# TensorE issue order inside an attention step, and straight-line key-chunk turns on TensorE

A Trainium2 kernel in raw Bass, reviewed for correctness before it was run.

## The reference

~~~python
import numpy as np
import jax
import jax.numpy as jnp
def _softmax(x, axis=-1):
    return jax.nn.softmax(x, axis=axis)
def _gelu(x):
    return jax.nn.gelu(x, approximate=True)
def _silu(x):
    return jax.nn.silu(x)
def _sigmoid(x):
    return jax.nn.sigmoid(x)
def _layernorm(x, axis=-1, eps=1e-05):
    m = jnp.mean(x, axis=axis, keepdims=True)
    v = jnp.var(x, axis=axis, keepdims=True)
    return (x - m) / jnp.sqrt(v + eps)
def _scatter_add(tgt, idx, src, axis=0):
    return tgt.at[idx].add(src)
def _segment_sum(src, seg, n):
    return jax.ops.segment_sum(src, seg, n)
kernel_name = 'mk_prb_d1_jaxref_r4_e77f19'
def setup_inputs(seed: int=0):
    np.random.seed(seed)
    _w = jnp.asarray
    def _L0_attn_setup():
        import jax, jax.numpy as jnp
        import numpy as np
        EMBED_DIM = 256
        NUM_HEADS = 16
        HEAD_DIM = EMBED_DIM // NUM_HEADS
        B, T = (2, 512)
        key = jax.random.key(seed)
        kx, kqkv, kout = jax.random.split(key, 3)
        x = jax.random.normal(kx, (B, T, EMBED_DIM), dtype=jnp.float32)
        bound = 1.0 / np.sqrt(EMBED_DIM)
        w_qkv = jax.random.uniform(kqkv, (EMBED_DIM, 3 * EMBED_DIM), dtype=jnp.float32, minval=-bound, maxval=bound)
        w_out = jax.random.uniform(kout, (EMBED_DIM, EMBED_DIM), dtype=jnp.float32, minval=-bound, maxval=bound)
        return {'x': x, 'w_qkv': w_qkv, 'w_out': w_out}
    _L0_attn_in = _L0_attn_setup()
    def _L0_ffn_setup():
        import jax, jax.numpy as jnp
        import numpy as np
        B, T, D, R, E = (32, 256, 256, 64, 8)
        key = jax.random.key(seed)
        ks = jax.random.split(key, 12)
        inp = {}
        inp['x'] = jax.random.normal(ks[0], (B, T, D), dtype=jnp.float32)
        inp['base_W'] = jax.random.normal(ks[1], (D, D), dtype=jnp.float32) * (1.0 / np.sqrt(D))
        inp['base_b'] = jax.random.normal(ks[2], (D,), dtype=jnp.float32) * 0.01
        inp['disc_mu'] = jax.random.normal(ks[3], (E, D), dtype=jnp.float32) * 0.5
        inp['disc_sigma'] = jax.random.uniform(ks[4], (E, D), dtype=jnp.float32, minval=0.5, maxval=1.5)
        inp['down_W'] = jax.random.normal(ks[5], (E, D, R), dtype=jnp.float32) * (1.0 / np.sqrt(D))
        inp['down_b'] = jax.random.normal(ks[6], (E, R), dtype=jnp.float32) * 0.01
        inp['up_W'] = jax.random.normal(ks[7], (E, R, D), dtype=jnp.float32) * (1.0 / np.sqrt(R))
        inp['up_b'] = jax.random.normal(ks[8], (E, D), dtype=jnp.float32) * 0.01
        inp['conv_W'] = jax.random.normal(ks[9], (E, D, D), dtype=jnp.float32) * 0.02
        inp['conv_b'] = jax.random.normal(ks[10], (E, D), dtype=jnp.float32) * 0.01
        return inp
    _L0_ffn_in = _L0_ffn_setup()
    _d = {'L0_attn_x': _L0_attn_in['x'], 'L0_attn_w_qkv': _L0_attn_in['w_qkv'], 'L0_attn_w_out': _L0_attn_in['w_out'], 'L0_ffn_base_W': _L0_ffn_in['base_W'], 'L0_ffn_base_b': _L0_ffn_in['base_b'], 'L0_ffn_disc_mu': _L0_ffn_in['disc_mu'], 'L0_ffn_disc_sigma': _L0_ffn_in['disc_sigma'], 'L0_ffn_down_W': _L0_ffn_in['down_W'], 'L0_ffn_down_b': _L0_ffn_in['down_b'], 'L0_ffn_up_W': _L0_ffn_in['up_W'], 'L0_ffn_up_b': _L0_ffn_in['up_b'], 'L0_ffn_conv_W': _L0_ffn_in['conv_W'], 'L0_ffn_conv_b': _L0_ffn_in['conv_b']}
    _x0 = _d['L0_attn_x']
    _d['L0_attn_x'] = jax.random.normal(jax.random.fold_in(jax.random.key(seed), 1), (1, 4096, 256), dtype=_x0.dtype)
    del _x0
    return _d
def reference(L0_attn_x, L0_attn_w_qkv, L0_attn_w_out, L0_ffn_base_W, L0_ffn_base_b, L0_ffn_disc_mu, L0_ffn_disc_sigma, L0_ffn_down_W, L0_ffn_down_b, L0_ffn_up_W, L0_ffn_up_b, L0_ffn_conv_W, L0_ffn_conv_b):
    def _L0_attn_ref(x, w_qkv, w_out):
        import jax, jax.numpy as jnp
        import numpy as np
        EMBED_DIM = 256
        NUM_HEADS = 16
        HEAD_DIM = EMBED_DIM // NUM_HEADS
        B, T = (2, 512)
        Bx, Tx, C = x.shape
        qkv = x @ w_qkv
        q, k, v = jnp.split(qkv, 3, axis=-1)
        def split_heads(t):
            return t.reshape(Bx, Tx, NUM_HEADS, HEAD_DIM).transpose(0, 2, 1, 3)
        q, k, v = (split_heads(q), split_heads(k), split_heads(v))
        scale = 1.0 / jnp.sqrt(jnp.float32(HEAD_DIM))
        scores = jnp.einsum('bhqd,bhkd->bhqk', q, k) * scale
        causal = jnp.tril(jnp.ones((Tx, Tx), dtype=bool))
        scores = jnp.where(causal, scores, jnp.float32(-jnp.inf))
        weights = jax.nn.softmax(scores, axis=-1)
        out = jnp.einsum('bhqk,bhkd->bhqd', weights, v)
        out = out.transpose(0, 2, 1, 3).reshape(Bx, Tx, C)
        return out @ w_out
    def _L0_ffn_ref(x, base_W, base_b, disc_mu, disc_sigma, down_W, down_b, up_W, up_b, conv_W, conv_b):
        import jax, jax.numpy as jnp
        import numpy as np
        B, T, D, R, E = (32, 256, 256, 64, 8)
        base = jnp.einsum('btd,od->bto', x, base_W) + base_b
        m1 = x.mean(axis=1)
        m2 = (x * x).mean(axis=1)
        inv_var = 1.0 / (disc_sigma * disc_sigma)
        losses = (jnp.einsum('bd,ed->eb', m2, inv_var) - 2.0 * jnp.einsum('bd,ed->eb', m1, disc_mu * inv_var) + jnp.sum(disc_mu * disc_mu * inv_var, axis=1)[:, None]) / D
        idx = jnp.argmin(losses, axis=0)
        Wd, bd = (down_W[idx], down_b[idx])
        Wu, bu = (up_W[idx], up_b[idx])
        Wc, bc = (conv_W[idx], conv_b[idx])
        h = jax.nn.relu(jnp.einsum('btd,bdr->btr', x, Wd) + bd[:, None, :])
        a = jnp.einsum('btr,brd->btd', h, Wu) + bu[:, None, :]
        y = jnp.einsum('btd,bod->bto', a, Wc) + bc[:, None, :]
        return base + y
    x = L0_attn_x
    xn = _layernorm(x, axis=-1)
    x = x + _L0_attn_ref(xn, L0_attn_w_qkv, L0_attn_w_out) + _L0_ffn_ref(xn, L0_ffn_base_W, L0_ffn_base_b, L0_ffn_disc_mu, L0_ffn_disc_sigma, L0_ffn_down_W, L0_ffn_down_b, L0_ffn_up_W, L0_ffn_up_b, L0_ffn_conv_W, L0_ffn_conv_b)
    return x
_drawn_inputs = setup_inputs
def setup_inputs(seed=0):
    import zlib
    import numpy as np
    out = dict(_drawn_inputs(seed))
    spreads = {}
    factors = {'L0_attn_w_qkv': 4.749,
     'L0_attn_w_out': 4.699,
     'L0_ffn_base_b': 31.832,
     'L0_ffn_down_b': 177.226,
     'L0_ffn_up_b': 64.0,
     'L0_ffn_conv_b': 33.527}
    for name, (base, spread) in spreads.items():
        noise = np.random.default_rng([zlib.crc32(name.encode()), seed]).standard_normal(out[name].shape)
        drawn = base * np.exp(spread * noise) if base else spread * noise
        out[name] = jnp.asarray(drawn.astype(out[name].dtype))
    for name, factor in factors.items():
        out[name] = (out[name] * factor).astype(out[name].dtype)
    return out
~~~

## The kernel before

This version passed the check below.

Parts that the change does not touch are left out, as marked.

~~~python
import concourse.bass as bass
from concourse import mybir
from contextlib import ExitStack
F32 = mybir.dt.float32
BF16 = mybir.dt.bfloat16
U32 = mybir.dt.uint32
ACT = mybir.ActivationFunctionType
ALU = mybir.AluOpType
AX = mybir.AxisListType
T = 4096
C = 256
HEADS = 16
D = C // HEADS
E = 8
R = 64
P = 128
CH = 512
NCH = T // CH
NT = CH // P
J = 4
NG = HEADS // J
NP = NG // 2
EPS = 1e-5
NEG = -3.0e38
SCALE = 0.25
PRODUCTS = [(0, 0), (0, 1), (1, 0), (1, 1), (0, 2), (2, 0)]
SK = D * len(PRODUCTS)
MR = 3 * J
SM = SK + MR
DMA = 16
Q_COUNT = DMA * len(PRODUCTS)
K_COUNT = DMA * (len(PRODUCTS) + 1)
def micro(qc, g, pos=0):
    return 2 * NT * qc * (qc + 1) + g * (NT * (qc + 1)) + pos
def item(qc, g):
    return NG * qc + g
def wait(eng, sem, value):
    if not isinstance(value, int) or value > 0:
        eng.wait_ge(sem, value)
def wait_apart(eng, sem, value, true_sem, true_value):
    wait(eng, sem, value)
    eng.wait_ge(true_sem, true_value)
def layernorm_projections(nc, io, scratch, first_loads):
    parts_d, v_d, rest_d = scratch
    with ExitStack() as ctx:
        def sb(name, shape, dt=F32):
            return ctx.enter_context(nc.sbuf_tensor(name, shape, dt))
        def sem(name):
            return ctx.enter_context(nc.semaphore(name))
# ... lines 50 to 84 left out
        best = sb("best", [1, 8])
        index = sb("index", [1, 8], U32)
        wdown = sb("wdown", [P, 2, R])
        bdown = sb("bdown", [R, 1])
# ... lines 89 to 95 left out
        tp = ctx.enter_context(nc.psum_tensor("tp", [P, 2, CH], F32))
        qk_ps = ctx.enter_context(nc.psum_tensor("qk_ps", [P, 2, CH], F32))
        vb_ps = ctx.enter_context(nc.psum_tensor("vb_ps", [P, 4, CH], F32))
# ... lines 99 to 133 left out
        def chunks(eng, body, peeled=False):
# ... lines 135 to 139 left out
            body(1, 1)
            with eng.Fori(1, NCH // 2 - 1) as pair:
                body(pair * 2, 0)
                body(pair * 2 + 1, 1)
            body(NCH - 2, 0)
            body(NCH - 1, 1)
        def x_rows(c):
            return io["x"][c * CH:(c + 1) * CH, :].rearrange("(t p) n -> p t n", p=P)
        W_COUNT = 8
        @block.sync
        def _(sp):
# ... lines 151 to 164 left out
            sp.wait_ge(index_ready, 1)
            expert = sp.value_load(index[0:1, 0:1], min_val=0, max_val=E - 1)
            sp.dma_start(wdown[:, :, :].rearrange("p a b -> p (a b)"),
                         io["down_W"][bass.ds(expert * P, P), :]).then_inc(expert_in, DMA)
# ... lines 169 to 186 left out
        def _(act):
# ... lines 188 to 197 left out
            def take_transposed(c, par):
                for h in range(2):
                    act.wait_ge(tp_ready, c * 2 + (h + 1))
                    if not isinstance(c, int) or c >= 2:
                        act.wait_ge(base_ready, (c - 1) * NT)
                        act.wait_ge(xnT_ready, c - 1)
# ... lines 204 to 211 left out
            def body(c, par):
                if not isinstance(c, int) or c + 2 < NCH:
                    root(c + 2)
                if not isinstance(c, int) or c + 1 < NCH:
                    take_transposed(c + 1, 1 - par)
                for u in range(4):
# ... lines 218 to 220 left out
                for t in range(NT):
                    act.wait_ge(v_psum, c * NT + (t + 1))
                    if t == 0 and (not isinstance(c, int) or c >= 2):
                        act.wait_ge(v_out[par], (c - par) * (DMA // 2))
                    nc.scalar.activation(vst[:, par, :, t, :],
# ... lines 226 to 241 left out
        def _(dve):
# ... lines 243 to 247 left out
            LN_STEPS = 7
            def layernorm(c, par):
# ... lines 250 to 270 left out
                assert step[0] == LN_STEPS
                if not isinstance(c, int) or c >= 2:
                    dve.wait_ge(tp_ready, (c - 1) * 2)
                for t in range(NT):
# ... lines 275 to 313 left out
            def choose():
                dve.wait_ge(loss_ready, 1)
                link(v.tensor_scalar(nloss[:, :], tp[0:1, 0, 0:E], -1.0 / C, None, ALU.mult))
                link(v.max(best[:, :], nloss[:, :]))
                v.max_index(index[:, :], best[:, :], nloss[:, :]).then_inc(index_ready, 1)
            for c in range(NCH):
                body(c, c % 2)
# ... lines 321 to 343 left out
        def _(pe):
# ... lines 345 to 362 left out
            def body(c, par):
                if not isinstance(c, int) or c + 1 < NCH:
                    transpose(c + 1, 1 - par)
                else:
                    choose()
                pe.wait_ge(tp_copied, c * 2 + 2)
# ... lines 369 to 390 left out
                                        start=(h == 0), stop=(h == 1))
            last.then_inc(wuc_psum, 1)
            pe.wait_ge(xnT_ready, NCH)
            pe.wait_ge(v_staged, NCH * NT)
            pe.wait_ge(base_added, NCH * NT)
            pe.wait_ge(rest_ready, NCH * 4)
            pe.wait_ge(wuc_ready, 1)
            def hidden(c, par):
                wait(pe, h_ready, c - 1)
                for h in range(2):
                    last = nc.tensor.matmul(qk_ps[0:R, par, :], wdown[:, h, :],
                                            xnT[:, h, bass.ds(c * CH, CH)], start=(h == 0), stop=(h == 1))
                last.then_inc(h_psum, 1)
            def ffn(c, par):
                if not isinstance(c, int) or c + 1 < NCH:
                    hidden(c + 1, 1 - par)
                pe.wait_ge(h_ready, c + 1)
                for t in range(NT):
                    wait(pe, ffn_added, c * NT + (t - 3))
                    nc.tensor.matmul(vb_ps[:, t, 0:C], hT[:, par, t * P:(t + 1) * P], wuc[:, :],
                                     start=True, stop=True).then_inc(ffn_ready, 1)
            hidden(0, 0)
            chunks(pe, ffn)
class FirstLoads:
    def __init__(self, nc, ctx, io, scratch):
        def sb(name, shape, dt=F32):
            return ctx.enter_context(nc.sbuf_tensor(name, shape, dt))
        self.io, (self.parts_d, self.v_d, _) = io, scratch
        self.k_0 = sb("k_0", [P, HEADS * CH], BF16)
        self.q_st = sb("q_st", [P, NG * J * CH], BF16)
        self.v_buf = sb("v_buf", [P, 2 * NCH * NT * J * D])
        self.k_in, self.q_in, self.v_in = (ctx.enter_context(nc.semaphore(n)) for n in ("k_in", "q_in", "v_in"))
    def load_k(self, sp, c, into):
        wait(sp, self.k_in, c * K_COUNT)
        kv = into.rearrange("p (h t) -> p h t", h=HEADS)
        for n, (_, part) in enumerate(PRODUCTS):
            src = self.parts_d[(3 + part) * C:(4 + part) * C, c * CH:(c + 1) * CH]
            sp.dma_start(kv[n * D:(n + 1) * D], src.rearrange("(h d) t -> d h t", d=D)).then_inc(self.k_in, DMA)
        sp.dma_start(kv[SK:SM], self.io["head_rows"].rearrange("r (h t) -> r h t", h=HEADS))\
          .then_inc(self.k_in, DMA)
    def load_q(self, sp, n, qc, g):
        wait(sp, self.q_in, n * Q_COUNT)
        for r, (part, _) in enumerate(PRODUCTS):
            src = self.parts_d[part * C + g * J * D:part * C + (g + 1) * J * D, qc * CH:(qc + 1) * CH]
            sp.dma_start(self.q_st[r * D:(r + 1) * D, g * J * CH:(g + 1) * J * CH]
                         .rearrange("p (j t) -> p j t", j=J),
                         src.rearrange("(j d) t -> d j t", d=D)).then_inc(self.q_in, DMA)
    def load_v(self, sp, n, g, count):
        wait(sp, self.v_in, n * DMA)
        sp.dma_start(self.v_buf[:, (n % 2) * NCH * 256:(n % 2) * NCH * 256 + count * 256],
                     self.v_d[g * P:(g + 1) * P, 0:count * 256]).then_inc(self.v_in, DMA)
    def start(self, sp):
        self.load_k(sp, 0, self.k_0[:, :])
        for g in range(3):
            self.load_q(sp, g, 0, g)
        self.load_v(sp, 0, 0, 1)
def attention(nc, io, scratch, out, loads):
    parts_d, v_d, rest_d = scratch
    with ExitStack() as ctx:
        def sb(name, shape, dt=F32):
            return ctx.enter_context(nc.sbuf_tensor(name, shape, dt))
        def sem(name):
            return ctx.enter_context(nc.semaphore(name))
        q_st, v_buf, k_0 = loads.q_st, loads.v_buf, loads.k_0
        k_in, q_in, v_in = loads.k_in, loads.q_in, loads.v_in
        k_st = sb("k_st", [P, (NCH - 1) * HEADS * CH], BF16)
        v_ring = sb("v_ring", [P, NT, J, 32])
        probs = sb("probs", [P, 2, J, CH])
        on = sb("on", [P, (NP + 1) * CH])
        o_pair = sb("o_pair", [P, CH])
        o_t = sb("o_t", [P, CH])
        l_rec = sb("l_rec", [P, CH // 32])
        rest = sb("rest", [P, NT, C])
        w_out = sb("w_out", [P, NP, C])
        ident = sb("ident_b", [P, P], BF16)
        mask = sb("mask", [P, CH], BF16)
        masked = sb("masked", [P, 2, CH], BF16)
        maxes = sb("maxes", [P, NCH + 1, NT * J])
        negmax = sb("negmax", [P, NT * J])
        negrest = sb("negrest", [P, NT * J])
        mparts = sb("mparts", [P, NT, P], BF16)
        s1 = ctx.enter_context(nc.psum_tensor("s1", [P, 4, CH], F32))
        s2 = ctx.enter_context(nc.psum_tensor("s2", [P, 2, CH], F32))
        acc = ctx.enter_context(nc.psum_tensor("acc", [P, CH], F32))
        mt_ps = ctx.enter_context(nc.psum_tensor("mt_ps", [P, 2 * CH], BF16))
        proj_ps = mt_ps[:, 0:2 * C].bitcast(F32)
        const_in = sem("const_in")
        set_up = sem("set_up2")
        rest_in = sem("rest_in")
        s1_ready = sem("s1_ready")
        s1_read = sem("s1_read")
        split_step = sem("split_step")
        m_ready = sem("m_ready")
        mt_ready = sem("mt_ready")
        m_placed = sem("m_placed")
        s2_ready = sem("s2_ready")
        exp_done = sem("exp_done")
        mask_done = sem("mask_done")
        v_ready = sem("v_ready")
        av_done = sem("av_done")
        acc_read = sem("acc_read")
        l_ready = sem("l_ready")
        scaled = sem("scaled")
        on_ready = sem("on_ready")
        proj_ready = sem("proj_ready")
        proj_added = sem("proj_added")
        out_done = sem("out_done")
        block = ctx.enter_context(nc.Block())
        SPLIT_STEPS = 4
        def k_at(rows, g, j, kc, at, n):
            if isinstance(kc, int) and kc == 0:
                return k_0[0:rows, bass.ds((g * J + j) * CH + at, n)]
            return k_st[0:rows, bass.ds((kc - 1) * (HEADS * CH) + ((g * J + j) * CH + at), n)]
        def items(eng, body, peeled=False):
            for qc in range(NCH):
                for half in range(2):
                    if peeled or half == 1 or qc in (0, 1, NCH - 1):
                        for gg in range(2):
                            body(qc, 2 * half + gg, half, gg)
                    else:
                        with eng.Fori(0, 2) as gg:
                            body(qc, gg, half, gg)
        def turns(eng, first, count, body):
            if count - first == 1:
                body(first)
            elif count > first:
                with eng.Fori(first, count) as k:
                    body(k)
        def ahead(qc, half, gg):
            if half == 0:
                return qc, gg + 2
            return (qc + 1, gg) if qc + 1 < NCH else None
        def on_slot(qc, pair):
            return qc % 2 if pair == 0 else 2
        def ahead_pairs(qc, half, k, i):
            extra = half
            last = isinstance(k, int) and k == qc
            both = [0, 1]
            if qc == 0:
                if half == 0:
                    return 2 * i, [(None, i, r) for r in both]
                return 4 * i, [(0, i, r) for r in both] + [(None, i, r) for r in both]
            spread = [(i // 2, i % 2), (NT // 2 + i // 2, i % 2)]
            if half == 0:
                if isinstance(k, int) and k == 0:
                    return i, [(0, *spread[0])]
                if last:
                    return NT + 8 * (k - 1) + 3 * i, [(None, i, r) for r in both] + [(0, *spread[1])]
                return (k - 1) * 8 + (NT + 2 * i), [(k, i, r) for r in both]
            if isinstance(k, int) and k == 0:
                return 2 * i, [(0, i, r) for r in both]
            if qc == 1:
                return 8 + 4 * i, [(None, i, r) for r in both] + [(1, i, r) for r in both]
            if isinstance(k, int) and k == 1:
                return 8 + 3 * i, [(2, i, r) for r in both] + [(1, *spread[0])]
            if last:
                return 20 + 8 * (k - 2) + 3 * i, [(None, i, r) for r in both] + [(1, *spread[1])]
            return (k - 2) * 8 + (20 + 2 * i), [(k + 1, i, r) for r in both]
        def pair_slot(qc, half, k, i):
            return ahead_pairs(qc, half, k if isinstance(k, int) else 2, i)[0] % 2
        def tail(qc, g):
            return isinstance(g, int) and qc == NCH - 1 and g >= 2
        def s2_bank(qc, g, j):
            return s1[:, j, :] if tail(qc, g) else s2[:, j % 2, :]
        @block.sync
        def _(sp):
            sp.dma_start(ident[:, :], io["identity_b"]).then_inc(const_in, DMA)
            sp.dma_start(mask[:, :], io["mask"]).then_inc(const_in, DMA)
            sp.dma_start(w_out[:, :, :], io["w_out"].rearrange("(g p) n -> p g n", p=P)).then_inc(const_in, DMA)
            loads.load_k(sp, 1, k_st[:, 0:HEADS * CH])
            def body(qc, g, half, gg):
                n = item(qc, g)
                if g == 0 and qc + 2 < NCH:
                    loads.load_k(sp, qc + 2, k_st[:, (qc + 1) * HEADS * CH:(qc + 2) * HEADS * CH])
                if n + 3 < NCH * NG:
                    wait(sp, s2_ready, micro(qc, g) * 4)
                    loads.load_q(sp, n + 3, *divmod(n + 3, NG))
                if n + 1 < NCH * NG:
                    wait(sp, v_ready, micro(qc, g))
                    loads.load_v(sp, n + 1, (n + 1) % NG, (n + 1) // NG + 1)
                if g == 1 and qc > 0:
                    load_rest(qc - 1)
                if g == 2 and qc > 0:
                    store(qc - 1)
            def load_rest(c):
                wait(sp, out_done, c * NT * DMA)
                sp.dma_start(rest[:, :, :], rest_d[c * CH:(c + 1) * CH, :]
                             .rearrange("(t p) n -> p t n", p=P)).then_inc(rest_in, DMA)
            def store(c):
                for t in range(NT):
                    sp.wait_ge(proj_added, c * NT + t + 1)
                    sp.dma_start(out[c * CH + t * P:c * CH + (t + 1) * P, :],
                                 rest[:, t, :]).then_inc(out_done, DMA)
            items(sp, body, peeled=True)
            load_rest(NCH - 1)
            store(NCH - 1)
            sp.wait_ge(out_done, NCH * NT * DMA)
        @block.tensor
        def _(pe):
            mm = nc.tensor.matmul
            def max_scores(qc, g, pair, slot, kc, t, r, heads=(0, 1)):
                n = P * (t + 1) if kc is None else CH
                if 0 in heads:
                    wait(pe, s1_read, micro(qc, g) * 2 + pair - 1)
                for j in [2 * r + h for h in heads]:
                    last = mm(s1[:, 2 * slot + j % 2, 0:n], q_st[0:SK, bass.ds(g * (J * CH) + (j * CH + t * P), P)],
                              k_at(SK, g, j, qc if kc is None else kc, 0, n), start=True, stop=True)
                if 1 in heads:
                    last.then_inc(s1_ready, 1)
            def scores(qc, g, pos, kc, i, j):
                q0 = i * P if kc is None else 0
                if tail(qc, g):
                    wait(pe, exp_done, micro(qc, g, pos) * 4 + (j - 3))
                else:
                    wait(pe, exp_done, micro(qc, g, pos) * 4 + (j - 1))
                mm(s2_bank(qc, g, j)[:, q0:CH], k_at(SM, g, j, qc if kc is None else kc, i * P, P),
                   q_st[0:SM, bass.ds(g * (J * CH) + (j * CH + q0), CH - q0)],
                   start=True, stop=True).then_inc(s2_ready, 1)
            def weigh(mu, i, diagonal, masks, first, final, taken):
                q0 = i * P if diagonal else 0
                if diagonal:
                    pe.wait_ge(mask_done, masks)
                else:
                    pe.wait_ge(exp_done, mu * 4 + 4)
                pe.wait_ge(v_ready, mu + 1)
                if first:
                    wait(pe, acc_read, taken)
                for j in range(J):
                    last = mm(acc[32 * j:32 * j + 32, q0:CH], v_ring[:, i, j, :], probs[:, i % 2, j, q0:CH],
                              start=first, stop=final, tile_position=(0, 32 * j))
                last.then_inc(av_done, 1)
            def transpose_maxima(n, projected):
                pe.wait_ge(m_ready, n + 1)
                wait(pe, m_placed, n * J)
                wait(pe, proj_added, projected * NT)
                for t in range(NT):
                    last = nc.tensor.transpose(mt_ps[:, t * P:(t + 1) * P], mparts[:, t, :], ident[:, :])
                last.then_inc(mt_ready, 1)
            def step(qc, g, pos, kc, i, pairs, late):
                for what in "s0 a0 a1 s1 L s2 b0 b1 s3 r".split():
                    if what[0] == "s":
                        scores(qc, g, pos, kc, i, int(what[1]))
                    elif what == "L":
                        late()
                    elif what == "r":
                        for pair in pairs[2:]:
                            max_scores(*pair)
                    else:
                        for pair in pairs["ab".index(what[0]):]["ab".index(what[0]) * 0:1]:
                            max_scores(*pair, heads=[int(what[1])])
            def project(c, t):
                if t == 0:
                    pe.wait_ge(on_ready, (c + 1) * NP)
                    pe.wait_ge(m_placed, min((c + 2) * NG, NCH * NG) * J)
                wait(pe, proj_added, c * NT + t)
                for pair in range(NP):
                    at = on_slot(c, pair) * CH + t * P
                    last = mm(proj_ps, on[:, at:at + P],
                              w_out[:, pair, :], start=(pair == 0), stop=(pair == NP - 1))
                last.then_inc(proj_ready, 1)
            pe.wait_ge(const_in, DMA * 3)
            pe.wait_ge(k_in, K_COUNT)
            for g in range(2):
                pe.wait_ge(q_in, (g + 1) * Q_COUNT)
                for t in range(NT):
                    for r in range(2):
                        max_scores(0, g, 2 * t + r, r, None, t, r)
            transpose_maxima(0, 0)
            def body(qc, g, half, gg):
                n = item(qc, g)
                start = micro(qc, g)
                nxt = ahead(qc, half, gg)
                masks = n * NT
                final = n + 1 == NCH * NG
                if nxt:
                    pe.wait_ge(q_in, (n + 3) * Q_COUNT)
                    if half == 1:
                        pe.wait_ge(k_in, (qc + 2) * K_COUNT)
                pe.wait_ge(m_placed, (n + 1) * J)
                if tail(qc, g):
                    pe.wait_ge(s1_read, micro(NCH, 0) * 2)
                def pairs(k, i):
                    if not nxt:
                        return []
                    first, work = ahead_pairs(qc, half, k, i)
                    slot = pair_slot(qc, half, k, i)
                    return [(*nxt, first + m, (slot + m) % 2, *w) for m, w in enumerate(work)]
                for i in range(NT):
                    def late():
                        if i:
                            weigh(start + (i - 1), i - 1, True, masks + i, i == 1, False, n)
                        elif n:
                            weigh(start - 1, NT - 1, n <= NG, masks, False, True, None)
                    step(qc, g, i, None, i, pairs(0, i), late)
                    if i == 1 and not final:
                        transpose_maxima(n + 1, max(0, qc - (g <= 2)))
                def full(k):
                    pos = k * NT
                    first = isinstance(k, int) and k == 1
                    for i in range(NT):
                        def late():
                            if i == 0 and first:
                                weigh(start + (NT - 1), NT - 1, True, masks + NT, False, False, None)
                            else:
                                weigh(start + (pos + (i - 1)), (i - 1) % NT, False, None, False, False, None)
                        step(qc, g, pos + i, k - 1, i, pairs(k, i), late)
                        if first and g == 2:
                            project(qc - 1, i)
                if qc:
                    full(1)
                turns(pe, 2, qc, full)
                if qc > 1:
                    full(qc)
            items(pe, body, peeled=True)
            weigh(micro(NCH, 0) - 1, NT - 1, False, None, False, True, None)
            for t in range(NT):
                project(NCH - 1, t)
        @block.scalar
        def _(act):
            def place_maxima(n, slot, j):
                act.wait_ge(mt_ready, n + 1)
                nc.scalar.activation(q_st[SK:SM, bass.ds(slot * (J * CH) + j * CH, CH)], mt_ps[SK:SM, 0:CH],
                                     ACT.Copy).then_inc(m_placed, 1)
            def exps(qc, g, pos, q0, i, after):
                mu = micro(qc, g, pos)
                for j in range(J):
                    act.wait_ge(s2_ready, mu * 4 + (j + 1))
                    if j == 0:
                        wait(act, av_done, mu - 1)
                    nc.scalar.activation(probs[:, i % 2, j, q0:CH], s2_bank(qc, g, j)[:, q0:CH], ACT.Exp,
                                         scale=SCALE).then_inc(exp_done, 1)
                    after(j)
            for j in range(J):
                place_maxima(0, 0, j)
            def body(qc, g, half, gg):
                n = item(qc, g)
                for i in range(NT):
                    def after(j):
                        if i >= 2 and j % 2 == 1 and not (isinstance(n, int) and n + 1 == NCH * NG):
                            place_maxima(n + 1, gg + 1 if half == 0 else gg * -3 + 3, 2 * (i - 2) + j // 2)
                    exps(qc, g, i, i * P, i, after)
                def full(kc):
                    for i in range(NT):
                        exps(qc, g, kc * NT + (NT + i), 0, i, lambda j: None)
                turns(act, 0, qc, full)
            items(act, body)
        @block.gpsimd
        def _(pool):
            nc.gpsimd.memset(v_ring[:, :, :, :], 0.0).then_inc(set_up, 1)
            pool.wait_ge(set_up, 1)
            nc.gpsimd.memset(v_ring[:, :, :, D:D + 1], 1.0).then_inc(set_up, 1)
            nc.gpsimd.memset(mparts[:, :, :], 0.0).then_inc(set_up, 1)
            pool.wait_ge(set_up, 3)
            def place_v(qc, g, gg, pos, at, i):
                mu = micro(qc, g, pos)
                wait_apart(pool, av_done, mu - 3, set_up, 3)
                nc.gpsimd.tensor_copy(v_ring[:, i, :, 0:D],
                                      v_buf[:, bass.ds(gg * (NCH * 256) + at, J * D)]
                                      .rearrange("p (j d) -> p j d", j=J)).then_inc(v_ready, 1)
            def normalise(n):
                pool.wait_ge(l_ready, n)
                wait(pool, on_ready, (n - 1) // 2)
                half = (n - 1) % 2
                dst = o_pair[:, :].rearrange("p (b h d) -> p b h d", h=2, d=D)[:, :, half, :]
                o = o_t[:, :].rearrange("p (b c) -> p b c", c=32)[:, :, 0:D]
                nc.gpsimd.tensor_tensor(dst, o, l_rec[:, :].unsqueeze(2).broadcast_to([P, CH // 32, D]),
                                        ALU.mult).then_inc(scaled, 1)
            def body(qc, g, half, gg):
                n = item(qc, g)
                pool.wait_ge(v_in, (n + 1) * DMA)
                def place(k, i):
                    kc = qc if isinstance(k, int) and k == 0 else k - 1
                    place_v(qc, g, gg, k * NT + i, kc * 256 + i * (J * D), i)
                steps = [(k, i) for k in range(2 if qc else 1) for i in range(NT)]
                for k, i in steps[0:2]:
                    place(k, i)
                for i in range(NT):
                    pool.wait_ge(exp_done, micro(qc, g, i) * 4 + 4)
                    sq = probs[:, i % 2, :, i * P:(i + 1) * P]
                    nc.gpsimd.affine_select(out=sq, in_=sq, compare_op=ALU.is_ge, fill=0.0, base=0,
                                            pattern=[[0, J], [1, P]], channel_multiplier=-1)\
                        .then_inc(mask_done, 1)
                    for s in steps[i + 2:i + 3]:
                        place(*s)
                    if i == 2 and n:
                        normalise(n)
                for s in steps[NT + 2:]:
                    place(*s)
                def full(k):
                    for i in range(NT):
                        place(k, i)
                turns(pool, 2, qc + 1, full)
            items(pool, body, peeled=True)
            normalise(NCH * NG)
        @block.vector
        def _(dve):
            v = nc.vector
            def reduce_pair(qc, g, pair, slot, kc, t, r):
                pair = micro(qc, g) * 2 + pair
                dve.wait_ge(s1_ready, pair + 1)
                if kc is None:
                    n = P * (t + 1)
                    wait(dve, s1_read, pair)
                    for j in (2 * r, 2 * r + 1):
                        last = v.tensor_tensor_reduce(
                            out=masked[:, j % 2, 0:n], in0=s1[:, 2 * slot + j % 2, 0:n], in1=mask[:, CH - n:CH], scale=1.0,
                            scalar=NEG, op0=ALU.add, op1=ALU.max, accum_out=maxes[:, 0, t * J + j:t * J + j + 1])
                else:
                    dst = maxes[:, bass.ds(kc + 1, 1), t * J + 2 * r:t * J + 2 * r + 2].rearrange("p a b -> p (a b)")
                    last = v.tensor_reduce(out=dst, in_=s1[:, 2 * slot:2 * slot + 2, :], axis=AX.X, op=ALU.max)
                last.then_inc(s1_read, 1)
            def split_maxima(qc, g):
                n = item(qc, g)
                done = [0]
                def link(ins):
                    done[0] += 1
                    ins.then_inc(split_step, 1)
                    dve.wait_ge(split_step, n * SPLIT_STEPS + done[0])
                dve.wait_ge(s1_read, (micro(qc, g) + NT * (qc + 1)) * 2)
                wait(dve, m_ready, n)
                link(v.tensor_reduce(out=negmax[:, :], in_=maxes[:, 0:qc + 1, :].rearrange("p k c -> p c k"),
                                     axis=AX.X, op=ALU.max, negate=True))
                wait(dve, mt_ready, n)
                part = mparts[:, :, SK:SM].rearrange("p t (j r) -> p t j r", r=3)
                full = negmax[:, :].rearrange("p (t j) -> p t j", j=J)
                left = negrest[:, :].rearrange("p (t j) -> p t j", j=J)
                link(v.tensor_copy(part[:, :, :, 0], full))
                link(v.tensor_tensor(left, full, part[:, :, :, 0], ALU.subtract))
                link(v.tensor_copy(part[:, :, :, 1], left))
                v.tensor_tensor(part[:, :, :, 2], left, part[:, :, :, 1], ALU.subtract).then_inc(m_ready, 1)
                assert done[0] == SPLIT_STEPS
            def take_acc(n, start):
                dve.wait_ge(av_done, start)
                wait(dve, scaled, n - 1)
                v.transpose(o_t[:, :], acc[:, :]).then_inc(acc_read, 1)
            def invert_sums(n):
                dve.wait_ge(acc_read, n)
                v.reciprocal(l_rec[:, :], o_t[:, :].rearrange("p (b c) -> p b c", c=32)[:, :, D]).then_inc(l_ready, 1)
            def put_back(n):
                qc, pair = divmod(n // 2 - 1, NP)
                slot = on_slot(qc, pair)
                dve.wait_ge(scaled, n)
                wait(dve, proj_ready, (qc - 1 if pair == 0 else qc) * NT)
                v.transpose(on[:, slot * CH:(slot + 1) * CH], o_pair[:, :]).then_inc(on_ready, 1)
            dve.wait_ge(set_up, 3)
            dve.wait_ge(const_in, DMA * 3)
            for g in range(2):
                for t in range(NT):
                    for r in range(2):
                        reduce_pair(0, g, 2 * t + r, r, None, t, r)
                split_maxima(0, g)
            def body(qc, g, half, gg):
                n = item(qc, g)
                nxt = ahead(qc, half, gg)
                def max_step(k, i):
                    if nxt:
                        first, work = ahead_pairs(qc, half, k, i)
                        slot = pair_slot(qc, half, k, i)
                        for m, w in enumerate(work):
                            reduce_pair(*nxt, first + m, (slot + m) % 2, *w)
                for i in range(NT):
                    max_step(0, i)
                    if n:
                        if i == 0:
                            take_acc(n, micro(qc, g))
                        if i == 1:
                            invert_sums(n)
                        if i == 3 and n % 2 == 0:
                            put_back(n)
                def full(k):
                    for i in range(NT):
                        max_step(k, i)
                        if isinstance(k, int) and k == 1 and g == 2:
                            add_projection(qc - 1, i)
                if qc:
                    full(1)
                if nxt:
                    turns(dve, 2, qc, full)
                    if qc > 1:
                        full(qc)
                    split_maxima(*nxt)
            def add_projection(c, t):
                if t == 0:
                    dve.wait_ge(rest_in, (c + 1) * DMA)
                dve.wait_ge(proj_ready, c * NT + t + 1)
                v.tensor_tensor(rest[:, t, :], proj_ps, rest[:, t, :], ALU.add).then_inc(proj_added, 1)
            items(dve, body, peeled=True)
            n = NCH * NG
            take_acc(n, micro(NCH, 0))
            invert_sums(n)
            put_back(n)
            for t in range(NT):
                add_projection(NCH - 1, t)
def build(nc, io, out):
    parts_d = nc.dram_tensor("qk_parts", (6 * C, T), BF16).ap()
    v_d = nc.dram_tensor("v_scratch", (NG * P, NCH * 256), F32).ap()
    rest_d = nc.dram_tensor("rest_scratch", (T, C), F32).ap()
    scratch = (parts_d, v_d, rest_d)
    with ExitStack() as ctx:
        loads = FirstLoads(nc, ctx, io, scratch)
        layernorm_projections(nc, io, scratch, loads.start)
        attention(nc, io, scratch, out, loads)
def kernel(**inputs):
    import ml_dtypes
    import numpy as np
    import concourse.bacc as bacc
    from concourse.bass_utils import run_bass_kernel_spmd
    def halves(w):
        return w.reshape(E, 2, P, -1).transpose(0, 2, 1, 3).reshape(E * P, -1)
    a = {k.replace("L0_ffn_", "").replace("L0_attn_", ""): np.asarray(v) for k, v in inputs.items()}
    up = np.concatenate([a["up_W"].transpose(0, 2, 1), a["up_b"][:, :, None]], axis=2)
    w_out = a["w_out"].reshape(NP, 2, J, D, C).transpose(0, 2, 1, 3, 4)
    head_rows = np.repeat(np.eye(J, dtype=ml_dtypes.bfloat16), 3, axis=0)
    head_rows = np.repeat(np.tile(head_rows, (1, NG)), CH, axis=1)
# ... lines 905 to 926 left out
    io = {k: nc.dram_tensor(f"in_{k}", v.shape, mybir.dt.from_np(v.dtype), kind="ExternalInput").ap()
          for k, v in arrays.items()}
    out = nc.dram_tensor("out_0", (T, C), F32, kind="ExternalOutput").ap()
# ... lines 930 to 933 left out
~~~

## The change

The change simplifies how TensorE interleaves three kinds of work in each attention step: the transposed scores, the look-ahead score pairs used for the row maxima, and the weighting of the previous step's probabilities by V. Each step now issues scores 0 and 1, up to two whole look-ahead pairs, scores 2 and 3, the previous step's weighting, and then any remaining pairs. A pair is again one unit of two matmuls with one wait and one increment. The middle key-chunk turns on TensorE become a Python loop, so that engine runs the attention phase as straight-line code with constant offsets and wait values.

~~~diff
--- before.py
+++ after.py
@@ -587,17 +587,15 @@
             sp.wait_ge(out_done, NCH * NT * DMA)
         @block.tensor
         def _(pe):
             mm = nc.tensor.matmul
-            def max_scores(qc, g, pair, slot, kc, t, r, heads=(0, 1)):
+            def max_scores(qc, g, pair, slot, kc, t, r):
                 n = P * (t + 1) if kc is None else CH
-                if 0 in heads:
-                    wait(pe, s1_read, micro(qc, g) * 2 + pair - 1)
-                for j in [2 * r + h for h in heads]:
+                wait(pe, s1_read, micro(qc, g) * 2 + pair - 1)
+                for j in (2 * r, 2 * r + 1):
                     last = mm(s1[:, 2 * slot + j % 2, 0:n], q_st[0:SK, bass.ds(g * (J * CH) + (j * CH + t * P), P)],
                               k_at(SK, g, j, qc if kc is None else kc, 0, n), start=True, stop=True)
-                if 1 in heads:
-                    last.then_inc(s1_ready, 1)
+                last.then_inc(s1_ready, 1)
             def scores(qc, g, pos, kc, i, j):
                 q0 = i * P if kc is None else 0
                 if tail(qc, g):
                     wait(pe, exp_done, micro(qc, g, pos) * 4 + (j - 3))
@@ -626,19 +624,16 @@
                 for t in range(NT):
                     last = nc.tensor.transpose(mt_ps[:, t * P:(t + 1) * P], mparts[:, t, :], ident[:, :])
                 last.then_inc(mt_ready, 1)
             def step(qc, g, pos, kc, i, pairs, late):
-                for what in "s0 a0 a1 s1 L s2 b0 b1 s3 r".split():
-                    if what[0] == "s":
-                        scores(qc, g, pos, kc, i, int(what[1]))
-                    elif what == "L":
-                        late()
-                    elif what == "r":
-                        for pair in pairs[2:]:
+                for j in range(J):
+                    scores(qc, g, pos, kc, i, j)
+                    if j == 1:
+                        for pair in pairs[0:2]:
                             max_scores(*pair)
-                    else:
-                        for pair in pairs["ab".index(what[0]):]["ab".index(what[0]) * 0:1]:
-                            max_scores(*pair, heads=[int(what[1])])
+                late()
+                for pair in pairs[2:]:
+                    max_scores(*pair)
             def project(c, t):
                 if t == 0:
                     pe.wait_ge(on_ready, (c + 1) * NP)
                     pe.wait_ge(m_placed, min((c + 2) * NG, NCH * NG) * J)
@@ -697,9 +692,10 @@
                         if first and g == 2:
                             project(qc - 1, i)
                 if qc:
                     full(1)
-                turns(pe, 2, qc, full)
+                for k in range(2, qc):
+                    full(k)
                 if qc > 1:
                     full(qc)
             items(pe, body, peeled=True)
             weigh(micro(NCH, 0) - 1, NT - 1, False, None, False, True, None)
~~~

## The check

The check is the build for the chip, then a run in the instruction-level simulator with its race detector on. The run must end, and the outputs must be finite and agree with the reference within bounds. The ways it can end:

A. it passes
B. a data race: two accesses to the same memory (SBUF, PSUM or DRAM) that nothing orders, a PSUM bank conflict among them
C. a semaphore race: a wait that different increments can meet, or an increment or clear that is not ordered with a wait and can change what the wait sees
D. deadlock or hang: instructions wait on each other for ever, whether the build finds the cycle, the simulator stops, or the run times out
E. NaN or inf turns up in an output or on the way
F. wrong values: finite, but they differ from the reference by more than the check allows
G. a read of memory that was never written or still holds another tile's data, or an access out of bounds
H. the build refuses the kernel: no space, an operand or instruction that the hardware rules do not allow, or a check of the builder such as low-precision accumulation
I. the chip stops the program with an error

## The review, before the run

Only TensorE's program order and one loop form change. The question is whether any wait on another engine relied on the old order, or whether the later `late()` closes a cycle. Below, mu is a step's global index.

**`late()` after scores 2 and 3 (deadlock).** Score j waits for `exp_done >= mu*4 + (j-1)`, so scores 2 and 3 need exps 0 and 1 of the same step. The exps of mu wait for `av_done >= mu - 1`, which is weigh(mu-2). That weigh is issued by `late()` of step mu-1, before step mu begins, so there is no cycle. In the tail, scores wait on `j-3`, the exps of step mu-1; those need weigh(mu-3), issued in step mu-2.

**GpSimd.** `place_v` for mu needs `av_done >= mu-3`, which is weigh(mu-4), issued in step mu-3. Mask i of an item waits only for that step's exps, and the places ahead of it need at most weigh(start+i-3). `late()` at step i needs mask i-1. `normalise(n)` after mask 2 needs `invert_sums(n)`, which VectorE runs at i = 1.

**VectorE against the pairs.** A pair waits for `s1_read >= base + pair - 1`, so pair p needs p-2 read. The second pair of a step now precedes `late()`; it needs only the last pair of the preceding step.
- For step 1 of an item, that read comes before `take_acc`.
- For step 2 it comes after `take_acc(n)`, which needs weigh(start-1) from step 0 and `scaled` n-1 from the item before.
- The `first` weigh at i = 1 waits `acc_read` n, which does not depend on step 1's pairs.
- With four pairs (as at qc 0, half 1), the third needs the first to be read, and VectorE reaches that without anything later from TensorE.

**Pair counts.** Half 0 with qc ≥ 1 gives 4 + 8(qc-1) + 12 = 8(qc+1). Half 1 with qc ≥ 2 gives 8 + 12 + 8(qc-2) + 12 = 8(qc+2), and qc = 1 gives 8 + 16 = 24. These match `micro(...)*2` per item. All totals are even, so slot parity holds. Each pair still increments `s1_ready` once, on its second matmul.

**Unrolled turns.** `for k in range(2, qc)` makes k an int in 2..qc-1. It never equals 0, 1 or qc, so `ahead_pairs` takes the same generic branch as VectorE's register k. `pair_slot` has the same parity, since the starts are multiples of 8 plus an even number. `k_at` gets kc >= 1 and uses `k_st`. qc = 3 already ran with an int through `turns`. Wait values reach about 2304, and the existing peeled code for qc = 7 already used constants of that size.

**Program-order dependences.** `load_q(n+3)` waits `s2_ready` up to item n and overwrites the q slot of item n-1. Work now after the last score of item n-1 is a weigh, which reads `probs` and `v_ring`, for qc 1 and g 2 a projection, which reads `on` and `w_out`, and pairs for item n+1, which read another slot. Safe.

**Other buffers.** `probs`, `v_ring`, `acc`, `mt_ps`, `mparts` and `on` are each guarded by a direct semaphore on their actual reader: `av_done`, `acc_read`, `m_placed`, `proj_added`, `mt_ready`, `proj_ready`.

**PSUM.** The two `s1` slots are disjoint bank pairs, and `s2` alternates banks behind `exp_done`. `acc` has no new weigh until `acc_read`. The tail's reuse of `s1` follows the wait for `s1_read >= micro(NCH, 0) * 2`, whose last pairs VectorE reads during item 29. No accumulation group is interleaved differently within a bank; `acc` gets its matmuls in the same order, so the sums are unchanged.

**Projection.** `project(qc-1, i)` still follows the step. Its waits on `on_ready`, `m_placed` and `proj_added` are met by item g = 0, by the maxima placed at i = 2 and 3, and by the previous `add_projection`.

**Shapes and build.** Operands and dtypes are the same. Empty `pairs` slices are harmless. TensorE's program grows by 240 unrolled steps less the removed loop bodies, with no new kind of instruction.

The least trusted place is the `first` weigh at i = 1, which now sits behind up to two pairs and all four scores of its step while waiting on VectorE; the trace above closes it.

A 94%, B 1.5%, C 0.5%, D 2%, E 0.3%, F 0.7%, G 0.3%, H 0.5%, I 0.2%

Forecast: A

## The result

The version passed the check.

## Which parts matter

Each of these was run through the same check:

- the change without its part at lines 591 to 599 (from `def max_scores(qc, g, pair, slot, kc, t, r, heads=(0, 1)):`) of the kernel before: passed the check
- the change without its part at lines 701 to 701 (from `turns(pe, 2, qc, full)`) of the kernel before: passed the check

## Why

**Delayed weighting.** `late()` now comes after scores 2 and 3 instead of between scores 1 and 2. Call the global step index mu.
- In program order, step mu on TensorE issues its four scores and then weigh(mu-1). Weigh(mu-2) stands in step mu-1, ahead of all of them.
- Outside the tail, score 2 waits with `wait(pe, exp_done, micro(qc, g, pos) * 4 + (j - 1))`, so it needs exp 0 of the same step.
- That exp waits with `wait(act, av_done, mu - 1)`, so it needs weigh(mu-2), which is already issued. No cycle forms on this chain, because `probs` has two slots, chosen by `i % 2`.

With one more step of delay, weigh(mu-2) would stand behind score 2 of step mu. Score 2 would wait for exp 0, exp 0 for that weigh, and the engines would hang. A single `probs` slot, with ScalarE waiting for `mu`, would do the same.

**Whole pairs between scores 1 and 2.** Pair p waits for `s1_read` to reach its base plus p - 1, so it needs only pair p-2 read. The second pair of a step therefore needs the last pair of the step before.
- VectorE reads that pair before the `take_acc`, `put_back`, `add_projection` or `split_maxima` that follows it.
- Later pairs, from the third pair of the next step on, may depend on those four, whose own needs are issued earlier. `take_acc` needs weigh(start-1) from step 0. `put_back` needs the mask after step 2's exps. `add_projection` needs `project(qc - 1, i)`, placed directly after the step. `split_maxima` at the end of item n needs `transpose_maxima(n + 1)`, issued after that item's step 1.
- Had the wait demanded pair p-1, the two `s1` slots would serialise. Had it demanded only p-3, TensorE could overwrite a slot VectorE is still reading.

**Counts.** `s1_ready` still rises once per pair, on the second matmul. With heads at its default `(0, 1)`, the old `max_scores` emits the same two matmuls, one wait and one increment. The run that kept lines 591 to 599 passed, as that equality requires.

**Straight-line turns.** `for k in range(2, qc)` gives integers that are never 0, 1 or qc, so `ahead_pairs` takes the branch that VectorE takes with a register. For a register, VectorE chooses the slot as if k were 2. TensorE now uses the real k. The starts are `(k - 1) * 8 + (NT + 2 * i)` and `(k - 2) * 8 + (20 + 2 * i)`, even for every k, so both engines pick slot 0 first. An odd number of pairs per turn would make them name different slots on alternate turns. A range ending at `qc + 1` would run the last turn twice against one on the other engines. The run that kept `turns(pe, 2, qc, full)` passed, so the new order holds with both loop forms.

**q slots.** `load_q(n + 3)` overwrites the slot of item n-1 once `s2_ready` covers that item's scores. TensorE work after the last score is a weigh and, for qc 1 and g 2, a projection, neither of which reads `q_st`, and pairs for a different item's slot.

**Not settled.** No run leaves out the new step order alone; the version before shows the old order passing, with the loop kept. The old order with straight-line turns is not run. Nothing shown gives a time for either version.

## On a chip

The pass says nothing about speed, and TensorE's program is longer now. The Trainium skill, in "Advanced Engine Details and Errata", describes an instruction cache of few large lines, larger in total on TensorE; whether the longer straight-line stream costs fetch time is not run.

## The review in hindsight

The forecast was right. The step that decided it was the chain through "The exps of mu wait for `av_done >= mu - 1`, which is weigh(mu-2)": it places the holder one step earlier in TensorE's order, so the later `late()` cannot close a cycle on that chain.

The pair analysis has a real gap. It works through `take_acc` at steps 1 and 2 but does not follow `put_back`, `add_projection` or `split_maxima`, which also stand between pair reads on VectorE. All three close from printed lines: the first needs `scaled`, from the `normalise(n)` that follows the mask of step 2, the second needs `project(qc - 1, i)`, which TensorE issues before the next step, and the third needs a `transpose_maxima` issued after step 1 of the same item.

The size estimate is loose. "240 unrolled steps" includes 16 for qc = 3, which was already straight-line. For qc 4 to 7, 224 steps replace 64 in loop bodies, a growth of 160.

## What to carry to other kernels

When work on one engine moves later in program order, find each instruction it now stands behind, follow that instruction's wait through the other engines, and check that the chain ends at something issued earlier. The depth of the buffer ring is one limit on how far the work can move. When one engine's loop is unrolled and its partner's is not, compare the slot and count formulas for a constant index and a register index, since the two engines must agree on every trip.
